# Setup phase rebalanced between ScalarE and VectorE: mixing-kernel split, evacuation of the aggregated weights, weight DMA queue, and the last tile's mid-transpose placement

A Trainium2 kernel in raw Bass, reviewed for correctness before it was run.

## The reference

~~~python
import numpy as np
import jax
import jax.numpy as jnp
def _softmax(x, axis=-1):
    return jax.nn.softmax(x, axis=axis)
def _gelu(x):
    return jax.nn.gelu(x, approximate=True)
def _silu(x):
    return jax.nn.silu(x)
def _sigmoid(x):
    return jax.nn.sigmoid(x)
def _layernorm(x, axis=-1, eps=1e-05):
    m = jnp.mean(x, axis=axis, keepdims=True)
    v = jnp.var(x, axis=axis, keepdims=True)
    return (x - m) / jnp.sqrt(v + eps)
def _scatter_add(tgt, idx, src, axis=0):
    return tgt.at[idx].add(src)
def _segment_sum(src, seg, n):
    return jax.ops.segment_sum(src, seg, n)
kernel_name = 'mk_adaln_ffn_d1_seqx_r4_8b305b'
def setup_inputs(seed: int=0):
    np.random.seed(seed)
    _w = jnp.asarray
    def _rec_inputs():
        import jax
        import jax.numpy as jnp
        _rk = jax.random.key(seed)
        x = -0.000125 + 0.9999 * jax.random.normal(jax.random.fold_in(_rk, 1), (128, 64, 1024), jnp.float32)
        _lenS = 64 - jax.random.randint(jax.random.fold_in(_rk, 7), (128,), 0, max(1, 64 // 4) + 1, jnp.int32)
        _lenS2 = 64 - jax.random.randint(jax.random.fold_in(_rk, 8), (128,), 0, max(1, 64 // 4) + 1, jnp.int32)
        cond_128 = 0.0061147 + 1.02565 * jax.random.normal(jax.random.fold_in(_rk, 11), (128, 128), jnp.float32)
        return (x, cond_128)
    x, cond_128 = _rec_inputs()
    def _L0_cond_setup():
        import jax, jax.numpy as jnp
        import numpy as np
        K = 8
        T = 1.0
        D_EMBD = 128
        IN_C = 64
        OUT_C = 64
        BS = 32
        H = 1024
        HID = 128
        key = jax.random.key(seed)
        ks = jax.random.split(key, 10)
        s = lambda fan_in: 1.0 / np.sqrt(fan_in)
        return {'x': jax.random.normal(ks[0], (BS, IN_C, H), dtype=jnp.float32), 'embedding': jax.random.normal(ks[1], (BS, D_EMBD), dtype=jnp.float32), 'W0': jax.random.normal(ks[2], (D_EMBD, HID), dtype=jnp.float32) * s(D_EMBD), 'b0': jnp.zeros((HID,), dtype=jnp.float32), 'W1': jax.random.normal(ks[3], (HID, HID), dtype=jnp.float32) * s(HID), 'b1': jnp.zeros((HID,), dtype=jnp.float32), 'W2': jax.random.normal(ks[4], (HID, K), dtype=jnp.float32) * s(HID), 'b2': jnp.zeros((K,), dtype=jnp.float32), 'weight': jax.random.normal(ks[5], (K, OUT_C, IN_C, 1), dtype=jnp.float32) * s(IN_C), 'bias_k': jax.random.normal(ks[6], (K, OUT_C), dtype=jnp.float32) * 0.1}
    _L0_cond_all = _L0_cond_setup()
    _L0_cond_in = {k: v for k, v in _L0_cond_all.items() if k in ('W0', 'b0', 'W1', 'b1', 'W2', 'b2', 'weight', 'bias_k')}
    del _L0_cond_all
    def _L0_ffn_setup():
        import jax, jax.numpy as jnp
        import numpy as np
        R = 16
        ALPHA = 32
        SCALING = ALPHA / R
        E = 8
        TOP_K = 2
        key = jax.random.key(seed)
        ks = jax.random.split(key, 5)
        B, S, D = (4, 512, 1024)
        x = jax.random.normal(ks[0], (B, S, D), dtype=jnp.float32)
        base_W = jax.random.normal(ks[1], (D, D), dtype=jnp.float32) * 0.02
        router_W = jax.random.normal(ks[2], (E, D), dtype=jnp.float32) * 0.02
        lora_A = jax.random.normal(ks[3], (E, D, R), dtype=jnp.float32) * 0.02
        lora_B = jax.random.normal(ks[4], (E, R, D), dtype=jnp.float32) * 0.02
        return {'x': x, 'base_W': base_W, 'router_W': router_W, 'lora_A': lora_A, 'lora_B': lora_B}
    _L0_ffn_all = _L0_ffn_setup()
    _L0_ffn_in = {k: v for k, v in _L0_ffn_all.items() if k in ('base_W', 'router_W', 'lora_A', 'lora_B')}
    del _L0_ffn_all
    return {'x': x, 'cond_128': cond_128, 'L0_cond_W0': _L0_cond_in['W0'], 'L0_cond_b0': _L0_cond_in['b0'], 'L0_cond_W1': _L0_cond_in['W1'], 'L0_cond_b1': _L0_cond_in['b1'], 'L0_cond_W2': _L0_cond_in['W2'], 'L0_cond_b2': _L0_cond_in['b2'], 'L0_cond_weight': _L0_cond_in['weight'], 'L0_cond_bias_k': _L0_cond_in['bias_k'], 'L0_ffn_base_W': _L0_ffn_in['base_W'], 'L0_ffn_router_W': _L0_ffn_in['router_W'], 'L0_ffn_lora_A': _L0_ffn_in['lora_A'], 'L0_ffn_lora_B': _L0_ffn_in['lora_B']}
def reference(x, cond_128, L0_cond_W0, L0_cond_b0, L0_cond_W1, L0_cond_b1, L0_cond_W2, L0_cond_b2, L0_cond_weight, L0_cond_bias_k, L0_ffn_base_W, L0_ffn_router_W, L0_ffn_lora_A, L0_ffn_lora_B):
    import jax
    import jax.numpy as jnp
    def _L0_cond_ref(x, embedding, W0, b0, W1, b1, W2, b2, weight, bias_k):
        import jax, jax.numpy as jnp
        import numpy as np
        K = 8
        T = 1.0
        D_EMBD = 128
        IN_C = 64
        OUT_C = 64
        BS = 32
        H = 1024
        HID = 128
        h = jax.nn.gelu(embedding @ W0 + b0, approximate=False)
        h = jax.nn.gelu(h @ W1 + b1, approximate=False)
        att = jax.nn.softmax((h @ W2 + b2) / T, axis=-1)
        agg_w = jnp.einsum('bk,koi->boi', att, weight[..., 0])
        agg_b = att @ bias_k
        out = jnp.einsum('boi,bih->boh', agg_w, x) + agg_b[:, :, None]
        return out
    def _L0_ffn_ref(x, base_W, router_W, lora_A, lora_B):
        import jax, jax.numpy as jnp
        import numpy as np
        R = 16
        ALPHA = 32
        SCALING = ALPHA / R
        E = 8
        TOP_K = 2
        base = jnp.einsum('bsd,od->bso', x, base_W)
        logits = jnp.einsum('bsd,ed->bse', x, router_W)
        probs = jax.nn.softmax(logits.astype(jnp.float32), axis=-1)
        top_vals, top_idx = jax.lax.top_k(probs, TOP_K)
        rw = top_vals / jnp.sum(top_vals, axis=-1, keepdims=True)
        w_dense = jnp.sum(jax.nn.one_hot(top_idx, E, dtype=rw.dtype) * rw[..., None], axis=-2).astype(x.dtype)
        mid = jnp.einsum('bsd,edr->bser', x, lora_A)
        mid = mid * w_dense[..., None]
        inc = jnp.einsum('bser,erd->bsd', mid, lora_B)
        return base + inc * SCALING
    x = x + _L0_ffn_ref(_L0_cond_ref(x, cond_128, L0_cond_W0, L0_cond_b0, L0_cond_W1, L0_cond_b1, L0_cond_W2, L0_cond_b2, L0_cond_weight, L0_cond_bias_k), L0_ffn_base_W, L0_ffn_router_W, L0_ffn_lora_A, L0_ffn_lora_B)
    return x
_drawn_inputs = setup_inputs
def setup_inputs(seed=0):
    import zlib
    import numpy as np
    out = dict(_drawn_inputs(seed))
    spreads = {'L0_cond_b0': (0.0, 0.789), 'L0_cond_b1': (0.0, 0.468), 'L0_cond_b2': (0.0, 0.448)}
    factors = {}
    for name, (base, spread) in spreads.items():
        noise = np.random.default_rng([zlib.crc32(name.encode()), seed]).standard_normal(out[name].shape)
        drawn = base * np.exp(spread * noise) if base else spread * noise
        out[name] = jnp.asarray(drawn.astype(out[name].dtype))
    for name, factor in factors.items():
        out[name] = (out[name] * factor).astype(out[name].dtype)
    return out
~~~

## The kernel before

This version passed the check below.

~~~python
import concourse.bass as bass
from concourse import mybir
from contextlib import ExitStack
def adaln_ffn_kernel(nc, x, cond, w0, b0, w1, b1, w2, b2, weight, bias_k, base_w, router_w, lora_a, lora_b, out):
    f32, f32r = mybir.dt.float32, mybir.dt.float32r
    ALU, ACT, AX = mybir.AluOpType, mybir.ActivationFunctionType, mybir.AxisListType
    B, C, D = x.shape
    P = 128
    PAR = P // C
    NT = B // PAR
    NC = D // P
    K = weight.shape[0]
    E, _, R = lora_a.shape
    ER = E * R
    NW = D + ER + E
    GW = -(-NW // 3 // 4) * 4
    GROUPS = [(0, GW), (GW, 2 * GW), (2 * GW, NW)]
    SIDE = D - 2 * GW
    SCALING = 32 / 16
    BANK = 512
    HALF = NC // 2
    XR = 4
    TOP = 2
    OG = BANK // B
    NA = C // PAR // OG
    Q = 32
    W_AFTER_AGG = {2: 2, 4: 3, 6: 4}
    W_LATE = 2 + len(W_AFTER_AGG)
    MK = 4
    x_t = x.rearrange("(t b) c d -> t (b c) d", b=PAR)
    out_t = out.rearrange("(t b) c d -> t (b c) d", b=PAR)
    bias_dram = nc.dram_tensor("bias_rows", [NT, PAR * C], f32)
    ctx = ExitStack()
    with ctx:
        def sb(name, shape, dt=f32):
            return ctx.enter_context(nc.sbuf_tensor(name, shape, dt))
        def sem(name):
            return ctx.enter_context(nc.semaphore(name))
        w_hi = sb("w_hi", [P, NC, NW], f32r)
        w_lo = sb("w_lo", [P, NC, NW], f32r)
        lb_hi = sb("lb_hi", [ER, D], f32r)
        lb_lo = sb("lb_lo", [ER, D], f32r)
        agg = sb("agg", [P, NT, C])
        x_sb = sb("x_sb", [P, XR, D])
        bias_sb = sb("bias_sb", [P, XR, P])
        mix_w = sb("mix_w", [P, XR, P])
        y_sum = sb("y_sum", [P, 2, BANK])
        y_hi = sb("y_hi", [P, 2, D], f32r)
        y_lo = sb("y_lo", [P, 2, D], f32r)
        out_sb = sb("out_sb", [P, 2, D])
        logits = sb("logits", [P, E])
        neg_max = sb("neg_max", [P, 1])
        beats = sb("beats", [P, E, 2 * E])
        ties = sb("ties", [P, E, E])
        earlier = sb("earlier", [P, E, E])
        rank = sb("rank", [P, E])
        chosen = sb("chosen", [P, E])
        exps = sb("exps", [P, E])
        picked = sb("picked", [P, E])
        total = sb("total", [P, 1])
        inv_total = sb("inv_total", [P, 1])
        gate = sb("gate", [P, E])
        mid = sb("mid", [P, ER])
        mid_hi = sb("mid_hi", [ER, P], f32r)
        mid_lo = sb("mid_lo", [ER, P], f32r)
        w_stage = sb("w_stage", [P, D // P, D])
        la_raw = sb("la_raw", [P, NC, E, R])
        lb_raw = out_sb[:, 0, :]
        rw_raw = out_sb[0:E, 1, :]
        mixk_raw = x_sb[:, :, :].rearrange("p s d -> p (s d)")
        mixk = sb("mixk", [P, C * C], f32r)
        att_rep = sb("att_rep", [P, P])
        att_parts = sb("att_parts", [P, B], f32r)
        ident = sb("ident", [P, P])
        warm = sb("warm", [P, 1])
        cond_sb = sb("cond_sb", [P, P])
        cond_t = sb("cond_t", [P, P])
        w0_sb, w1_sb = sb("w0_sb", [P, P]), sb("w1_sb", [P, P])
        w2_sb = sb("w2_sb", [P, K])
        b0_sb, b1_sb = sb("b0_sb", [P, 1]), sb("b1_sb", [P, 1])
        b2_sb = sb("b2_sb", [P, K])
        h1, h2 = sb("h1", [P, P]), sb("h2", [P, P])
        att = sb("att", [P, K])
        att_nm = sb("att_nm", [P, 1])
        att_sum = sb("att_sum", [P, 1])
        att_t = sb("att_t", [K, B])
        bk_sb = sb("bk_sb", [K, C])
        bias_rows = sb("bias_rows_sb", [B, C])
        acc = [[ctx.enter_context(nc.psum_tensor(f"acc{s}{h}", [P, BANK], f32)) for h in range(3)] for s in range(2)]
        y_ps = [ctx.enter_context(nc.psum_tensor(f"y_ps{h}", [P, BANK], f32)) for h in range(2)]
        side = [acc[s][2] for s in range(2)]
        MID = slice(SIDE, SIDE + ER)
        mid_ps = y_ps[1][:, 0:P]
        cond_in, mix_in, bk_in, rw_in, la_in, lb_in = (sem(n) for n in (
            "cond_in", "mix_in", "bk_in", "rw_in", "la_in", "lb_in"))
        mlp_in = [sem(f"mlp_in{n}") for n in range(3)]
        w_in = [sem(f"w_in{s}") for s in range(D // P)]
        zeros_set, consts_set = sem("zeros_set"), sem("consts_set")
        cond_on_pe, cond_t_ready = sem("cond_on_pe"), sem("cond_t_ready")
        mlp_mm, mlp_act, att_step, att_exp = sem("mlp_mm"), sem("mlp_act"), sem("att_step"), sem("att_exp")
        att_tr, att_t_ready, bias_mm, bias_ready, bias_out = (sem(n) for n in (
            "att_tr", "att_t_ready", "bias_mm", "bias_ready", "bias_out"))
        w_tr, w_hi_set, w_lo_set = sem("w_tr"), sem("w_hi_set"), sem("w_lo_set")
        rw_tr, rw_hi_set, rw_lo_set = sem("rw_tr"), sem("rw_hi_set"), sem("rw_lo_set")
        la_hi_set, la_lo_set, lb_hi_set, lb_lo_set = (sem(n) for n in (
            "la_hi_set", "la_lo_set", "lb_hi_set", "lb_lo_set"))
        mixk_zero, mixk_hi_set, mixk_set, att_hi_set, att_lo_set = (sem(n) for n in (
            "mixk_zero", "mixk_hi_set", "mixk_set", "att_hi_set", "att_lo_set"))
        agg_mm, agg_taken = sem("agg_mm"), sem("agg_taken")
        x_in = [sem(f"x_in{s}") for s in range(XR)]
        mix_w_in = [sem(f"mix_w_in{s}") for s in range(XR)]
        MIX_W = 16 * (PAR + 1)
        mixed, y_sum_ready, y_hi_ready, y_lo_ready = (sem(n) for n in (
            "mixed", "y_sum_ready", "y_hi_ready", "y_lo_ready"))
        main_done, route_step, exps_ready, mid_tr, mid_hi_ready, mid_lo_ready = (sem(n) for n in (
            "main_done", "route_step", "exps_ready", "mid_tr", "mid_hi_ready", "mid_lo_ready"))
        up_done, out_ready = sem("up_done"), sem("out_ready")
        out_stored = [sem(f"out_stored{s}") for s in range(2)]
        ROUTE = 12
        def from_tile(t, n):
            return t >= n if isinstance(t, int) else True
        def before_tile(t, n):
            return t < n if isinstance(t, int) else True
        def over_tiles(eng, body):
            for t in range(XR):
                body(t, t)
            with eng.Fori(1, NT // XR - 1) as i:
                for k in range(XR):
                    body(i * XR + k, k)
            for t in range(NT - XR, NT):
                body(t, t % XR)
        block = ctx.enter_context(nc.Block())
        @block.sync
        def _(sp):
            sp.dma_start(cond_sb[:, :], cond).then_inc(cond_in, 16)
            sp.dma_start(w0_sb[:, :], w0).then_inc(mlp_in[0], 16)
            sp.dma_start(b0_sb[:, :], b0.rearrange("(p a) -> p a", a=1)).then_inc(mlp_in[0], 16)
            sp.dma_start(w1_sb[:, :], w1).then_inc(mlp_in[1], 16)
            sp.dma_start(b1_sb[:, :], b1.rearrange("(p a) -> p a", a=1)).then_inc(mlp_in[1], 16)
            sp.dma_start(w2_sb[:, :], w2).then_inc(mlp_in[2], 16)
            sp.dma_start(b2_sb[:, :], b2.partition_broadcast(P)).then_inc(mlp_in[2], 16)
            sp.dma_start(bk_sb[:, :], bias_k).then_inc(bk_in, 16)
            for g in range(D // P):
                sp.dma_start(w_stage[:, g, :], base_w[g * P:(g + 1) * P, :]).then_inc(w_in[g], 16)
            for c in range(NC):
                sp.dma_start(la_raw[:, c, :, :],
                             lora_a[:, c * P:(c + 1) * P, :].rearrange("e p r -> p e r")).then_inc(la_in, 16)
            sp.dma_start(lb_raw[:, :], lora_b.rearrange("e r d -> (e r) d")).then_inc(lb_in, 16)
            sp.dma_start(rw_raw[:, :], router_w).then_inc(rw_in, 16)
            def mixing_weights(t, k):
                for b in range(PAR):
                    part = slice(b * C, (b + 1) * C)
                    sp.dma_start(mix_w[part, k, part], agg[part, t, :]).then_inc(mix_w_in[k], 16)
                sp.dma_start(bias_sb[:, k, :], bias_dram[t, :].partition_broadcast(P)).then_inc(mix_w_in[k], 16)
            def load(t, k):
                sp.wait_ge(out_ready, 3 * (t - XR) + 3)
                sp.dma_start(x_sb[:, k, :], x_t[t, :, :]).then_inc(x_in[k], 16)
                mixing_weights(t, k)
            sp.wait_ge(mixk_set, MK)
            sp.dma_start(x_sb[:, 0, :], x_t[0, :, :]).then_inc(x_in[0], 16)
            sp.wait_ge(bias_ready, 1)
            sp.dma_start(bias_dram.rearrange("t (b c) -> (t b) c", b=PAR), bias_rows[:, :]).then_inc(bias_out, 16)
            sp.wait_ge(bias_out, 16)
            sp.wait_ge(agg_taken, PAR * PAR * NA)
            sp.wait_ge(zeros_set, 4)
            mixing_weights(0, 0)
            for k in range(1, XR):
                sp.dma_start(x_sb[:, k, :], x_t[k, :, :]).then_inc(x_in[k], 16)
                mixing_weights(k, k)
            with sp.Fori(1, NT // XR) as i:
                for k in range(XR):
                    load(i * XR + k, k)
        @block.gpsimd
        def _(pool):
            nc.gpsimd.memset(ident[:, :], 0.0).then_inc(zeros_set, 1)
            nc.gpsimd.memset(earlier[:, :, :], 1.0).then_inc(zeros_set, 1)
            pool.wait_ge(zeros_set, 2)
            nc.gpsimd.affine_select(out=ident[:, :], in_=ident[:, :], compare_op=ALU.not_equal, fill=1.0,
                                    base=0, pattern=[[-1, P]], channel_multiplier=1).then_inc(consts_set, 1)
            nc.gpsimd.affine_select(out=earlier[:, :, :], in_=earlier[:, :, :], compare_op=ALU.is_gt, fill=0.0,
                                    base=0, pattern=[[1, E], [-1, E]], channel_multiplier=0).then_inc(consts_set, 1)
            nc.gpsimd.memset(mixk_raw[:, C * C // 2:], 0.0).then_inc(mixk_zero, 1)
            nc.gpsimd.memset(att_rep[:, :], 0.0).then_inc(zeros_set, 1)
            nc.gpsimd.memset(mix_w[:, :, :], 0.0).then_inc(zeros_set, 1)
            pool.wait_ge(la_hi_set, 1)
            nc.gpsimd.tensor_tensor(w_lo[:, :, D:D + ER], la_raw[:, :, :, :].rearrange("p c e r -> p c (e r)"),
                                    w_hi[:, :, D:D + ER].bitcast(f32), ALU.subtract).then_inc(la_lo_set, 1)
            pool.wait_ge(lb_hi_set, 1)
            nc.gpsimd.tensor_tensor(lb_lo[:, :], lb_raw[:, :], lb_hi[:, :].bitcast(f32),
                                    ALU.subtract).then_inc(lb_lo_set, 1)
        @block.tensor
        def _(pe):
            def transpose_w(g):
                pe.wait_ge(w_in[g], 16)
                for h in range(2):
                    if g >= 2:
                        pe.wait_ge(w_lo_set, 2 * (g - 2) + h + 1)
                    for j in range(HALF):
                        c = h * HALF + j
                        last = nc.tensor.transpose(acc[g % 2][h][:, j * P:(j + 1) * P],
                                                   w_stage[:, g, c * P:(c + 1) * P], ident[:, :])
                    last.then_inc(w_tr, 1)
            def mixing_kernels(n):
                pe.wait_ge(mixk_set, n * MK // NA + 1)
                if n >= 2:
                    pe.wait_ge(agg_taken, PAR * PAR * (n - 1))
                for j in range(OG):
                    o = (OG * n + j) * PAR * C
                    last = nc.tensor.matmul(y_ps[n % 2][:, j * B:(j + 1) * B], mixk[:, o:o + PAR * C],
                                            att_parts[:, :], start=True, stop=True)
                last.then_inc(agg_mm, 1)
            pe.wait_ge(consts_set, 2)
            pe.wait_ge(cond_in, 16)
            nc.tensor.transpose(side[0][:, 0:P], cond_sb[:, :], ident[:, :]).then_inc(cond_on_pe, 1)
            pe.wait_ge(cond_t_ready, 1)
            pe.wait_ge(mlp_in[0], 32)
            nc.tensor.matmul(side[1][:, 0:P], w0_sb[:, :], cond_t[:, :], start=True, stop=True).then_inc(mlp_mm, 1)
            pe.wait_ge(mlp_act, 1)
            pe.wait_ge(mlp_in[1], 32)
            nc.tensor.matmul(side[0][:, 0:P], w1_sb[:, :], h1[:, :], start=True, stop=True).then_inc(mlp_mm, 1)
            pe.wait_ge(mlp_act, 2)
            pe.wait_ge(mlp_in[2], 32)
            nc.tensor.matmul(side[1][:, 0:K], h2[:, :], w2_sb[:, :], start=True, stop=True).then_inc(mlp_mm, 1)
            transpose_w(0)
            pe.wait_ge(att_step, 4)
            nc.tensor.transpose(side[0][:, 0:B], att_rep[:, :], ident[:, :]).then_inc(att_tr, 1)
            transpose_w(1)
            pe.wait_ge(bk_in, 16)
            pe.wait_ge(att_t_ready, 1)
            pe.wait_ge(att_lo_set, 2)
            nc.tensor.matmul(side[0][:, 0:C], att_t[:, :], bk_sb[:, :], start=True, stop=True).then_inc(bias_mm, 1)
            for n in range(NA):
                mixing_kernels(n)
                if n in W_AFTER_AGG:
                    transpose_w(W_AFTER_AGG[n])
            for g in range(W_LATE, D // P - 1):
                transpose_w(g)
            pe.wait_ge(rw_in, 16)
            for c in range(NC):
                last = nc.tensor.transpose(side[1][:, c * E:(c + 1) * E], rw_raw[:, c * P:(c + 1) * P],
                                           ident[0:E, 0:E])
            last.then_inc(rw_tr, 1)
            def mix_chunk(t, k, c):
                h, j = c // HALF, c % HALF
                if c == 0:
                    pe.wait_ge(x_in[k], (t - k) * (16 // XR) + 16)
                    pe.wait_ge(mix_w_in[k], (t - k) * (MIX_W // XR) + MIX_W)
                if j == 0:
                    if isinstance(t, int) and t == 0:
                        pe.wait_ge(agg_taken, PAR * PAR * NA)
                    else:
                        pe.wait_ge(y_sum_ready, 2 * (t - 1) + h + 1)
                    if h == 1 and from_tile(t, 2):
                        pe.wait_ge(mid_hi_ready, t - 1)
                        pe.wait_ge(mid_lo_ready, t - 1)
                last = nc.tensor.matmul(y_ps[h][:, j * P:(j + 1) * P], x_sb[:, k, c * P:(c + 1) * P], mix_w[:, k, :],
                                        start=True, stop=True)
                if j == HALF - 1:
                    last.then_inc(mixed, 1)
            def main_chunk(t, k, c):
                if c % HALF == 0:
                    pe.wait_ge(y_hi_ready, 2 * t + c // HALF + 1)
                    pe.wait_ge(y_lo_ready, 2 * t + c // HALF + 1)
                if c == 0 and from_tile(t, 2):
                    pe.wait_ge(out_ready, 3 * (t - 2) + 3)
                last = main_products(k, c, range(3))
                if c == NC - 1:
                    last.then_inc(main_done, 1)
            def main_products(k, c, groups):
                s = k % 2
                for y, w, first, final in ((y_hi, w_hi, True, False), (y_hi, w_lo, False, False),
                                           (y_lo, w_hi, False, True)):
                    for g in groups:
                        a, z = GROUPS[g]
                        last = nc.tensor.matmul(acc[s][g][:, 0:z - a], y[:, s, c * P:(c + 1) * P], w[:, c, a:z],
                                                start=(c == 0 and first), stop=(c == NC - 1 and final))
                return last
            def transpose_mid(t, k):
                pe.wait_ge(route_step, ROUTE * t + ROUTE)
                pe.wait_ge(y_sum_ready, 2 * min(t + 1, NT - 1) + 2 if isinstance(t, int) else 2 * t + 4)
                nc.tensor.transpose(mid_ps, mid[:, :], ident[:, :]).then_inc(mid_tr, 1)
            def up(t, k):
                pe.wait_ge(mid_hi_ready, t + 1)
                pe.wait_ge(mid_lo_ready, t + 1)
                for g in range(3):
                    up_group(k, g)
            def up_group(k, g):
                a, z = GROUPS[g][0], min(GROUPS[g][1], D)
                for m, w, final in ((mid_hi, lb_hi, False), (mid_hi, lb_lo, False), (mid_lo, lb_hi, True)):
                    last = nc.tensor.matmul(acc[k % 2][g][:, 0:z - a], m[:, :], w[:, a:z], start=False, stop=final,
                                            skip_group_check=True)
                last.then_inc(up_done, 1)
            for c in range(NC):
                mix_chunk(0, 0, c)
            transpose_w(D // P - 1)
            pe.wait_ge(w_hi_set, 2 * NC)
            pe.wait_ge(w_lo_set, 2 * NC)
            pe.wait_ge(rw_hi_set, 1)
            pe.wait_ge(rw_lo_set, 1)
            pe.wait_ge(la_lo_set, 1)
            pe.wait_ge(lb_lo_set, 1)
            def tile(t, k):
                if isinstance(t, int) and t == NT - 1:
                    return last_tile(t, k)
                for c in range(NC):
                    main_chunk(t, k, c)
                    mix_chunk(t + 1, (k + 1) % XR, c)
                    if c == 2 and from_tile(t, 1):
                        transpose_mid(t - 1, (k - 1) % XR)
                    if c == 4 and from_tile(t, 1):
                        up(t - 1, (k - 1) % XR)
            def last_tile(t, k):
                pe.wait_ge(out_ready, 3 * (t - 2) + 3)
                for g in (2, 1, 0):
                    for c in range(NC):
                        if g == 2 and c % HALF == 0:
                            pe.wait_ge(y_hi_ready, 2 * t + c // HALF + 1)
                            pe.wait_ge(y_lo_ready, 2 * t + c // HALF + 1)
                        last = main_products(k, c, (g,))
                        if g == 2 and c == NC - 1:
                            last.then_inc(main_done, 1)
                            transpose_mid(t - 1, (k - 1) % XR)
                        if g == 1 and c == HALF:
                            up(t - 1, (k - 1) % XR)
                        if g == 0 and c == HALF:
                            transpose_mid(t, k)
                    if g == 0:
                        pe.wait_ge(mid_hi_ready, t + 1)
                        pe.wait_ge(mid_lo_ready, t + 1)
                        for u in (2, 1, 0):
                            up_group(k, u)
            over_tiles(pe, tile)
        @block.scalar
        def _(act):
            nc.scalar.activation(warm[:, :], nc.const_aps.tensor(0.0, (P, 1)), ACT.Gelu)
            act.wait_ge(mixk_zero, 2)
            for q in range(P // Q):
                act.dma_start(mixk_raw[q * Q:q * Q + K, :],
                              weight.rearrange("k o i a -> k (o i a)")).then_inc(mix_in, 16)
            def take_w(g):
                for h in range(2):
                    act.wait_ge(w_tr, 2 * g + h + 1)
                    nc.scalar.activation(w_hi[:, h * HALF:(h + 1) * HALF, g * P:(g + 1) * P],
                                         acc[g % 2][h][:, :].rearrange("p (c n) -> p c n", c=HALF),
                                         ACT.Copy).then_inc(w_hi_set, 1)
            act.wait_ge(mlp_mm, 1)
            nc.scalar.activation(h1[:, :], side[1][:, 0:P], ACT.Gelu, bias=b0_sb[:, :]).then_inc(mlp_act, 1)
            act.wait_ge(mlp_mm, 2)
            nc.scalar.activation(h2[:, :], side[0][:, 0:P], ACT.Gelu, bias=b1_sb[:, :]).then_inc(mlp_act, 1)
            nc.scalar.activation(warm[:, :], nc.const_aps.tensor(0.0, (P, 1)), ACT.Exp)
            act.wait_ge(att_step, 2)
            nc.scalar.activation(exps[:, :], att[:, :], ACT.Exp, bias=att_nm[:, :],
                                 accum_out=att_sum[:, :]).then_inc(att_exp, 1)
            take_w(0)
            act.wait_ge(att_tr, 1)
            nc.scalar.activation(att_parts[:, :], side[0][:, 0:B], ACT.Copy).then_inc(att_hi_set, 1)
            take_w(1)
            def take_agg(n):
                act.wait_ge(agg_mm, n + 1)
                for o in range(PAR):
                    for b in range(PAR):
                        src = y_ps[n % 2][o * C:(o + 1) * C, :].rearrange("i (j t b) -> i b t j", j=OG, b=PAR)
                        dst = agg[b * C:(b + 1) * C, :, :].rearrange("i t (n j o) -> i n o t j", j=OG, o=PAR)
                        nc.scalar.copy(dst[:, n, o, :, :], src[:, b, :, :]).then_inc(agg_taken, 1)
            for n in range(NA):
                take_agg(n)
                if n in W_AFTER_AGG:
                    take_w(W_AFTER_AGG[n])
            act.wait_ge(la_in, 16 * NC)
            nc.scalar.activation(w_hi[:, :, D:D + ER], la_raw[:, :, :, :].rearrange("p c e r -> p c (e r)"),
                                 ACT.Copy).then_inc(la_hi_set, 1)
            act.wait_ge(lb_in, 16)
            nc.scalar.activation(lb_hi[:, :], lb_raw[:, :], ACT.Copy).then_inc(lb_hi_set, 1)
            for g in range(W_LATE, D // P - 1):
                take_w(g)
            act.wait_ge(rw_tr, 1)
            nc.scalar.activation(w_hi[:, :, D + ER:NW], side[1][:, 0:NC * E].rearrange("p (c e) -> p c e", c=NC),
                                 ACT.Copy).then_inc(rw_hi_set, 1)
            def split_y(t, k, h):
                act.wait_ge(y_sum_ready, 2 * t + h + 1)
                if from_tile(t, 2):
                    act.wait_ge(main_done, t - 1)
                nc.scalar.activation(y_hi[:, k % 2, h * BANK:(h + 1) * BANK], y_sum[:, h, :],
                                     ACT.Copy).then_inc(y_hi_ready, 1)
            def exponents(t, k):
                act.wait_ge(route_step, ROUTE * t + 2)
                nc.scalar.activation(exps[:, :], logits[:, :], ACT.Exp, bias=neg_max[:, :]).then_inc(exps_ready, 1)
            def split_mid(t, k):
                act.wait_ge(mid_tr, t + 1)
                if from_tile(t, 1):
                    act.wait_ge(up_done, 3 * t)
                nc.scalar.activation(mid_hi[:, :], mid_ps, ACT.Copy).then_inc(mid_hi_ready, 1)
            split_y(0, 0, 0)
            take_w(D // P - 1)
            def tile(t, k):
                if from_tile(t, 1):
                    exponents(t - 1, (k - 1) % XR)
                split_y(t, k, 1)
                if from_tile(t, 1):
                    split_mid(t - 1, (k - 1) % XR)
                if before_tile(t, NT - 1):
                    split_y(t + 1, (k + 1) % XR, 0)
                if isinstance(t, int) and t == NT - 1:
                    exponents(t, k)
                if from_tile(t, 1):
                    store(t - 1, (k - 1) % XR)
            def store(t, k):
                act.wait_ge(out_ready, 3 * t + 3)
                act.dma_start(out_t[t, :, :], out_sb[:, k % 2, :]).then_inc(out_stored[k % 2], 16)
            over_tiles(act, tile)
            split_mid(NT - 1, (NT - 1) % XR)
            for n, g in enumerate((2, 1, 0)):
                a, z = GROUPS[g][0], min(GROUPS[g][1], D)
                act.wait_ge(out_ready, 3 * (NT - 1) + n + 1)
                act.dma_start(out_t[NT - 1, :, a:z], out_sb[:, (NT - 1) % 2, a:z]).then_inc(out_stored[1], 16)
            act.wait_ge(out_stored[0], 16 * (NT // 2))
            act.wait_ge(out_stored[1], 16 * (NT // 2 - 1 + 3))
        @block.vector
        def _(dve):
            def take_w(g):
                for h in range(2):
                    dve.wait_ge(w_hi_set, 2 * g + h + 1)
                    w = (slice(None), slice(h * HALF, (h + 1) * HALF), slice(g * P, (g + 1) * P))
                    nc.vector.tensor_tensor(w_lo[w], acc[g % 2][h][:, :].rearrange("p (c n) -> p c n", c=HALF),
                                            w_hi[w].bitcast(f32), ALU.subtract).then_inc(w_lo_set, 1)
            nc.vector.memset(mixk_raw[:, :C * C // 2], 0.0).then_inc(mixk_zero, 1)
            dve.wait_ge(cond_on_pe, 1)
            nc.vector.tensor_copy(cond_t[:, :], side[0][:, 0:P]).then_inc(cond_t_ready, 1)
            dve.wait_ge(mlp_mm, 3)
            nc.vector.tensor_tensor(att[:, :], side[1][:, 0:K], b2_sb[:, :], ALU.add).then_inc(att_step, 1)
            dve.wait_ge(att_step, 1)
            nc.vector.tensor_reduce(att_nm[:, :], att[:, :], AX.X, ALU.max, negate=True).then_inc(att_step, 1)
            dve.wait_ge(att_exp, 1)
            nc.vector.reciprocal(att_sum[:, :], att_sum[:, :]).then_inc(att_step, 1)
            dve.wait_ge(att_step, 3)
            dve.wait_ge(zeros_set, 3)
            nc.vector.tensor_scalar(att_rep[:, :].rearrange("b (q k) -> b q k", k=Q)[:, :, 0:K],
                                    exps[:, :].unsqueeze(1).broadcast_to([B, P // Q, K]), att_sum[:, :], None,
                                    ALU.mult).then_inc(att_step, 1)
            def split_mixk(m):
                cols = slice(m * C * C // MK, (m + 1) * C * C // MK)
                nc.vector.tensor_copy(mixk[:, cols], mixk_raw[:, cols]).then_inc(mixk_hi_set, 1)
                dve.wait_ge(mixk_hi_set, m + 1)
                nc.vector.tensor_tensor(mixk[2 * Q:, cols], mixk_raw[2 * Q:, cols], mixk[2 * Q:, cols].bitcast(f32),
                                        ALU.subtract).then_inc(mixk_set, 1)
            dve.wait_ge(mix_in, 16 * P // Q)
            split_mixk(0)
            dve.wait_ge(att_hi_set, 1)
            nc.vector.tensor_copy(att_t[:, :], side[0][0:K, 0:B]).then_inc(att_t_ready, 1)
            for q in (1, 3):
                rows = slice(q * Q, (q + 1) * Q)
                nc.vector.tensor_tensor(att_parts[rows, :], side[0][rows, 0:B], att_parts[rows, :].bitcast(f32),
                                        ALU.subtract).then_inc(att_lo_set, 1)
            take_w(0)
            dve.wait_ge(bias_mm, 1)
            nc.vector.tensor_copy(bias_rows[:, :], side[0][:, 0:C]).then_inc(bias_ready, 1)
            split_mixk(1)
            take_w(1)
            split_mixk(2)
            take_w(2)
            split_mixk(3)
            for g in range(3, D // P - 1):
                take_w(g)
            dve.wait_ge(rw_hi_set, 1)
            rw = (slice(None), slice(None), slice(D + ER, NW))
            nc.vector.tensor_tensor(w_lo[rw], side[1][:, 0:NC * E].rearrange("p (c e) -> p c e", c=NC),
                                    w_hi[rw].bitcast(f32), ALU.subtract).then_inc(rw_lo_set, 1)
            def add_bias(t, k, h):
                if h == 0:
                    dve.wait_ge(mix_w_in[k], (t - k) * (MIX_W // XR) + MIX_W)
                dve.wait_ge(mixed, 2 * t + h + 1)
                nc.vector.tensor_tensor(y_sum[:, h, :].rearrange("p (c r) -> p c r", c=HALF),
                                        y_ps[h][:, :].rearrange("p (c r) -> p c r", c=HALF),
                                        bias_sb[:, k, :].unsqueeze(1).broadcast_to([P, HALF, P]),
                                        ALU.add).then_inc(y_sum_ready, 1)
            def split_y(t, k, h):
                dve.wait_ge(y_hi_ready, 2 * t + h + 1)
                cols = slice(h * BANK, (h + 1) * BANK)
                nc.vector.tensor_tensor(y_lo[:, k % 2, cols], y_sum[:, h, :], y_hi[:, k % 2, cols].bitcast(f32),
                                        ALU.subtract).then_inc(y_lo_ready, 1)
            def route_logits(t, k):
                dve.wait_ge(main_done, t + 1)
                nc.vector.tensor_copy(logits[:, :], side[k % 2][:, SIDE + ER:SIDE + ER + E]).then_inc(route_step, 1)
                dve.wait_ge(route_step, ROUTE * t + 1)
                nc.vector.tensor_reduce(neg_max[:, :], logits[:, :], AX.X, ALU.max, negate=True).then_inc(route_step, 1)
            def route_choice(t, k):
                other = logits[:, :].unsqueeze(1).broadcast_to([P, E, E])
                own = logits[:, :].unsqueeze(2).broadcast_to([P, E, E])
                nc.vector.tensor_tensor(beats[:, :, 0:E], other, own, ALU.is_gt).then_inc(route_step, 1)
                nc.vector.tensor_tensor(ties[:, :, :], other, own, ALU.is_equal).then_inc(route_step, 1)
                dve.wait_ge(route_step, ROUTE * t + 4)
                nc.vector.tensor_tensor(beats[:, :, E:2 * E], ties[:, :, :], earlier[:, :, :],
                                        ALU.mult).then_inc(route_step, 1)
                dve.wait_ge(route_step, ROUTE * t + 5)
                nc.vector.tensor_reduce(rank[:, :], beats[:, :, :], AX.X, ALU.add).then_inc(route_step, 1)
                dve.wait_ge(route_step, ROUTE * t + 6)
                nc.vector.tensor_scalar(chosen[:, :], rank[:, :], float(TOP), None, ALU.is_lt).then_inc(route_step, 1)
            def route_weigh(t, k):
                dve.wait_ge(route_step, ROUTE * t + 7)
                dve.wait_ge(exps_ready, t + 1)
                nc.vector.tensor_tensor(picked[:, :], exps[:, :], chosen[:, :], ALU.mult).then_inc(route_step, 1)
                dve.wait_ge(route_step, ROUTE * t + 8)
                nc.vector.tensor_reduce(total[:, :], picked[:, :], AX.X, ALU.add).then_inc(route_step, 1)
                dve.wait_ge(route_step, ROUTE * t + 9)
                nc.vector.reciprocal(inv_total[:, :], total[:, :]).then_inc(route_step, 1)
                dve.wait_ge(route_step, ROUTE * t + 10)
                nc.vector.tensor_scalar(gate[:, :], picked[:, :], inv_total[:, :], SCALING,
                                        ALU.mult, ALU.mult).then_inc(route_step, 1)
                dve.wait_ge(route_step, ROUTE * t + 11)
                if from_tile(t, 1):
                    dve.wait_ge(mid_tr, t)
                nc.vector.tensor_tensor(mid[:, :].rearrange("p (e r) -> p e r", e=E),
                                        side[k % 2][:, MID].rearrange("p (e r) -> p e r", e=E),
                                        gate[:, :].unsqueeze(2).broadcast_to([P, E, R]),
                                        ALU.mult).then_inc(route_step, 1)
            def split_mid(t, k):
                dve.wait_ge(mid_hi_ready, t + 1)
                nc.vector.tensor_tensor(mid_lo[:, :], mid_ps, mid_hi[:, :].bitcast(f32),
                                        ALU.subtract).then_inc(mid_lo_ready, 1)
            def add_x(t, k, groups=(0, 1, 2)):
                if from_tile(t, 2):
                    dve.wait_ge(out_stored[k % 2], 8 * (t - k % 2))
                for n, g in enumerate(groups):
                    a, z = GROUPS[g][0], min(GROUPS[g][1], D)
                    dve.wait_ge(up_done, 3 * t + n + 1)
                    nc.vector.tensor_tensor(out_sb[:, k % 2, a:z], acc[k % 2][g][:, 0:z - a], x_sb[:, k, a:z],
                                            ALU.add).then_inc(out_ready, 1)
            add_bias(0, 0, 0)
            split_y(0, 0, 0)
            take_w(D // P - 1)
            def tile(t, k):
                if from_tile(t, 1):
                    route_logits(t - 1, (k - 1) % XR)
                add_bias(t, k, 1)
                if from_tile(t, 1):
                    route_choice(t - 1, (k - 1) % XR)
                    route_weigh(t - 1, (k - 1) % XR)
                split_y(t, k, 1)
                if from_tile(t, 1):
                    split_mid(t - 1, (k - 1) % XR)
                if before_tile(t, NT - 1):
                    add_bias(t + 1, (k + 1) % XR, 0)
                    split_y(t + 1, (k + 1) % XR, 0)
                if isinstance(t, int) and t == NT - 1:
                    route_logits(t, k)
                    route_choice(t, k)
                    route_weigh(t, k)
                if from_tile(t, 1):
                    add_x(t - 1, (k - 1) % XR)
            over_tiles(dve, tile)
            last = (NT - 1, (NT - 1) % XR)
            split_mid(*last)
            add_x(*last, groups=(2, 1, 0))
    return nc
_INS = ['x', 'cond_128', 'L0_cond_W0', 'L0_cond_b0', 'L0_cond_W1', 'L0_cond_b1', 'L0_cond_W2', 'L0_cond_b2',
        'L0_cond_weight', 'L0_cond_bias_k', 'L0_ffn_base_W', 'L0_ffn_router_W', 'L0_ffn_lora_A', 'L0_ffn_lora_B']
def kernel(**inputs):
    import numpy as np
    import concourse.bacc as bacc
    from concourse.bass_utils import run_bass_kernel_spmd
    nc = bacc.Bacc("TRN2", target_bir_lowering=False, num_devices=1)
    arrays, args = {}, []
    for name in _INS:
        a = np.ascontiguousarray(inputs[name])
        arrays[f"in_{name}"] = a
        args.append(nc.dram_tensor(f"in_{name}", a.shape, mybir.dt.from_np(a.dtype), kind="ExternalInput").ap())
    shape = inputs['x'].shape
    args.append(nc.dram_tensor("out", shape, mybir.dt.float32, kind="ExternalOutput").ap())
    adaln_ffn_kernel(nc, *args)
    r = run_bass_kernel_spmd(nc, [arrays], core_ids=[0])
    return r.results[0]["out"]
~~~

## The change

The change shortens the setup before the first tile by sharing work between two engines. ScalarE takes the high-part rounding of three of the four `mixk` pieces. VectorE takes the `o == 1` half of every odd aggregation block out of PSUM. The `weight` DMAs move from the ScalarE queue to SP behind the first `base_w` row block, and the `base_w` transposes are interleaved one aggregation step earlier. In the last tile, the transpose of the previous tile's `mid` and its up-projection move later, so TensorE has matmuls to run while routing finishes.

~~~diff
--- before.py
+++ after.py
@@ -23,10 +23,11 @@
     TOP = 2
     OG = BANK // B
     NA = C // PAR // OG
     Q = 32
-    W_AFTER_AGG = {2: 2, 4: 3, 6: 4}
+    W_AFTER_AGG = {1: 2, 3: 3, 5: 4}
     W_LATE = 2 + len(W_AFTER_AGG)
+    MIXK_AFTER_AGG = {0: 3}
     MK = 4
     x_t = x.rearrange("(t b) c d -> t (b c) d", b=PAR)
     out_t = out.rearrange("(t b) c d -> t (b c) d", b=PAR)
     bias_dram = nc.dram_tensor("bias_rows", [NT, PAR * C], f32)
@@ -128,8 +129,15 @@
                 for k in range(XR):
                     body(i * XR + k, k)
             for t in range(NT - XR, NT):
                 body(t, t % XR)
+        def mixk_piece(m):
+            return slice(m * C * C // MK, (m + 1) * C * C // MK)
+        def take_agg(copy, n, o):
+            for b in range(PAR):
+                src = y_ps[n % 2][o * C:(o + 1) * C, :].rearrange("i (j t b) -> i b t j", j=OG, b=PAR)
+                dst = agg[b * C:(b + 1) * C, :, :].rearrange("i t (n j o) -> i n o t j", j=OG, o=PAR)
+                copy(dst[:, n, o, :, :], src[:, b, :, :]).then_inc(agg_taken, 1)
         block = ctx.enter_context(nc.Block())
         @block.sync
         def _(sp):
             sp.dma_start(cond_sb[:, :], cond).then_inc(cond_in, 16)
@@ -141,8 +149,13 @@
             sp.dma_start(b2_sb[:, :], b2.partition_broadcast(P)).then_inc(mlp_in[2], 16)
             sp.dma_start(bk_sb[:, :], bias_k).then_inc(bk_in, 16)
             for g in range(D // P):
                 sp.dma_start(w_stage[:, g, :], base_w[g * P:(g + 1) * P, :]).then_inc(w_in[g], 16)
+                if g == 0:
+                    sp.wait_ge(mixk_zero, 2)
+                    for q in range(P // Q):
+                        sp.dma_start(mixk_raw[q * Q:q * Q + K, :],
+                                     weight.rearrange("k o i a -> k (o i a)")).then_inc(mix_in, 16)
             for c in range(NC):
                 sp.dma_start(la_raw[:, c, :, :],
                              lora_a[:, c * P:(c + 1) * P, :].rearrange("e p r -> p e r")).then_inc(la_in, 16)
             sp.dma_start(lb_raw[:, :], lora_b.rearrange("e r d -> (e r) d")).then_inc(lb_in, 16)
@@ -318,10 +331,11 @@
                             pe.wait_ge(y_lo_ready, 2 * t + c // HALF + 1)
                         last = main_products(k, c, (g,))
                         if g == 2 and c == NC - 1:
                             last.then_inc(main_done, 1)
+                        if g == 1 and c == 1:
                             transpose_mid(t - 1, (k - 1) % XR)
-                        if g == 1 and c == HALF:
+                        if g == 1 and c == 5:
                             up(t - 1, (k - 1) % XR)
                         if g == 0 and c == HALF:
                             transpose_mid(t, k)
                     if g == 0:
@@ -332,12 +346,8 @@
             over_tiles(pe, tile)
         @block.scalar
         def _(act):
             nc.scalar.activation(warm[:, :], nc.const_aps.tensor(0.0, (P, 1)), ACT.Gelu)
-            act.wait_ge(mixk_zero, 2)
-            for q in range(P // Q):
-                act.dma_start(mixk_raw[q * Q:q * Q + K, :],
-                              weight.rearrange("k o i a -> k (o i a)")).then_inc(mix_in, 16)
             def take_w(g):
                 for h in range(2):
                     act.wait_ge(w_tr, 2 * g + h + 1)
                     nc.scalar.activation(w_hi[:, h * HALF:(h + 1) * HALF, g * P:(g + 1) * P],
@@ -353,18 +363,22 @@
                                  accum_out=att_sum[:, :]).then_inc(att_exp, 1)
             take_w(0)
             act.wait_ge(att_tr, 1)
             nc.scalar.activation(att_parts[:, :], side[0][:, 0:B], ACT.Copy).then_inc(att_hi_set, 1)
+            def mixk_high(m):
+                nc.scalar.activation(mixk[:, mixk_piece(m)], mixk_raw[:, mixk_piece(m)],
+                                     ACT.Copy).then_inc(mixk_hi_set, 1)
+            act.wait_ge(mix_in, 16 * P // Q)
+            mixk_high(1)
             take_w(1)
-            def take_agg(n):
+            mixk_high(2)
+            for n in range(NA):
                 act.wait_ge(agg_mm, n + 1)
-                for o in range(PAR):
-                    for b in range(PAR):
-                        src = y_ps[n % 2][o * C:(o + 1) * C, :].rearrange("i (j t b) -> i b t j", j=OG, b=PAR)
-                        dst = agg[b * C:(b + 1) * C, :, :].rearrange("i t (n j o) -> i n o t j", j=OG, o=PAR)
-                        nc.scalar.copy(dst[:, n, o, :, :], src[:, b, :, :]).then_inc(agg_taken, 1)
-            for n in range(NA):
-                take_agg(n)
+                take_agg(nc.scalar.copy, n, 0)
+                if n % 2 == 0:
+                    take_agg(nc.scalar.copy, n, 1)
+                if n in MIXK_AFTER_AGG:
+                    mixk_high(MIXK_AFTER_AGG[n])
                 if n in W_AFTER_AGG:
                     take_w(W_AFTER_AGG[n])
             act.wait_ge(la_in, 16 * NC)
             nc.scalar.activation(w_hi[:, :, D:D + ER], la_raw[:, :, :, :].rearrange("p c e r -> p c (e r)"),
@@ -436,31 +450,37 @@
             dve.wait_ge(zeros_set, 3)
             nc.vector.tensor_scalar(att_rep[:, :].rearrange("b (q k) -> b q k", k=Q)[:, :, 0:K],
                                     exps[:, :].unsqueeze(1).broadcast_to([B, P // Q, K]), att_sum[:, :], None,
                                     ALU.mult).then_inc(att_step, 1)
-            def split_mixk(m):
-                cols = slice(m * C * C // MK, (m + 1) * C * C // MK)
-                nc.vector.tensor_copy(mixk[:, cols], mixk_raw[:, cols]).then_inc(mixk_hi_set, 1)
+            def mixk_low(m):
+                cols = mixk_piece(m)
                 dve.wait_ge(mixk_hi_set, m + 1)
                 nc.vector.tensor_tensor(mixk[2 * Q:, cols], mixk_raw[2 * Q:, cols], mixk[2 * Q:, cols].bitcast(f32),
                                         ALU.subtract).then_inc(mixk_set, 1)
             dve.wait_ge(mix_in, 16 * P // Q)
-            split_mixk(0)
+            nc.vector.tensor_copy(mixk[:, mixk_piece(0)], mixk_raw[:, mixk_piece(0)]).then_inc(mixk_hi_set, 1)
+            mixk_low(0)
             dve.wait_ge(att_hi_set, 1)
             nc.vector.tensor_copy(att_t[:, :], side[0][0:K, 0:B]).then_inc(att_t_ready, 1)
             for q in (1, 3):
                 rows = slice(q * Q, (q + 1) * Q)
                 nc.vector.tensor_tensor(att_parts[rows, :], side[0][rows, 0:B], att_parts[rows, :].bitcast(f32),
                                         ALU.subtract).then_inc(att_lo_set, 1)
+            mixk_low(1)
             take_w(0)
+            mixk_low(2)
             dve.wait_ge(bias_mm, 1)
             nc.vector.tensor_copy(bias_rows[:, :], side[0][:, 0:C]).then_inc(bias_ready, 1)
-            split_mixk(1)
             take_w(1)
-            split_mixk(2)
-            take_w(2)
-            split_mixk(3)
-            for g in range(3, D // P - 1):
+            for n in range(NA):
+                if n % 2 == 1:
+                    dve.wait_ge(agg_mm, n + 1)
+                    take_agg(nc.vector.tensor_copy, n, 1)
+                if n in MIXK_AFTER_AGG:
+                    mixk_low(MIXK_AFTER_AGG[n])
+                if n in W_AFTER_AGG:
+                    take_w(W_AFTER_AGG[n])
+            for g in range(W_LATE, D // P - 1):
                 take_w(g)
             dve.wait_ge(rw_hi_set, 1)
             rw = (slice(None), slice(None), slice(D + ER, NW))
             nc.vector.tensor_tensor(w_lo[rw], side[1][:, 0:NC * E].rearrange("p (c e) -> p c e", c=NC),
~~~

## The check

The check is the build for the chip, then a run in the instruction-level simulator with its race detector on. The run must end, and the outputs must be finite and agree with the reference within bounds. The ways it can end:

A. it passes
B. a data race: two accesses to the same memory (SBUF, PSUM or DRAM) that nothing orders, a PSUM bank conflict among them
C. a semaphore race: a wait that different increments can meet, or an increment or clear that is not ordered with a wait and can change what the wait sees
D. deadlock or hang: instructions wait on each other for ever, whether the build finds the cycle, the simulator stops, or the run times out
E. NaN or inf turns up in an output or on the way
F. wrong values: finite, but they differ from the reference by more than the check allows
G. a read of memory that was never written or still holds another tile's data, or an access out of bounds
H. the build refuses the kernel: no space, an operand or instruction that the hardware rules do not allow, or a check of the builder such as low-precision accumulation
I. the chip stops the program with an error

## The review, before the run

**Aggregation banks `y_ps[0]` and `y_ps[1]` (least trusted).** TensorE refills bank `n % 2` after `pe.wait_ge(agg_taken, PAR * PAR * (n - 1))`. Before the change, only ScalarE incremented `agg_taken`, four times per block in order. The value 4(n-1) therefore meant that blocks 0..n-2 had been read.

Now odd blocks receive two increments from ScalarE and two from VectorE on the same counter. The total is still 32, so the waits for `PAR * PAR * NA` hold. The partial waits are the problem.

- n=2 needs 4. VectorE's first increments follow `mixk_low(3)`. That waits for `mixk_high(3)`, which ScalarE issues after all four copies of block 0. This wait is closed.
- n=3 needs 8, meant as 4 (block 0) + 2 + 2 (block 1). ScalarE does not wait for VectorE's half of block 1. After `take_agg(nc.scalar.copy, 1, 0)` it does `take_w(2)`, then waits `agg_mm >= 3`. `mixing_kernels(2)` supplies that after `agg_taken >= 4`. ScalarE alone then reaches 4+2+2 = 8 with half of block 2. TensorE may overwrite `y_ps[1]` while VectorE still has rows 64..127 of block 1 to read.
- n=4 needs 12, and the reverse can happen. VectorE may take block 3 once `agg_mm >= 4`, which does not require block 2 to be drained. 4+4+2 from ScalarE's first half of block 2, plus 2 from VectorE's block 3, gives 12 while ScalarE's `(2, 1)` is outstanding.

Nothing else closes these. `transpose_w(2)` and `transpose_w(3)` wait on `w_in[g]`, raised by the `base_w` DMAs, and on `w_lo_set` up to 2 and 4, which are `take_w(0)` and `take_w(1)`. `mixk_set` reaches its last value before VectorE's first evacuation. Likely timing gives the intended order, so values may come out right, but the waits do not prove it.

**`mixk_hi_set`.** The same pattern appears earlier. VectorE increments it for piece 0 and ScalarE for pieces 1 to 3. `mixk_low(0)` waits for 1 to cover VectorE's own copy of piece 0. ScalarE's `mixk_high(1)` waits on `att_tr` and `mix_in`, neither of which follows that copy, so its increment can supply the 1. The Trainium skill's VectorE page says that program order alone does not make a same-engine read-after-write safe. Later thresholds 2, 3 and 4 are sound once piece 0 has landed.

**Shared bank reads.** ScalarE reads rows 0..63 and VectorE rows 64..127 of one bank, unordered. These are different quadrants, which the skill's PSUM page reports as clean. In `agg` the two write interleaved columns (`o` innermost), with no shared element.

**Checked and safe.**
- `mix_in`: four DMAs of 16 from SP, and both consumers wait for 64. SP's `mixk_zero >= 2` comes from two memsets that do not depend on SP.
- `x_sb` aliasing: SP loads x after `mixk_set >= 4`. Each low split follows its high split, so ScalarE's reads of `mixk_raw` are covered.
- Piece index: blocks 0–1 use piece 0, 2–3 piece 1, and so on; `n * MK // NA + 1` matches.
- `acc` reuse: `transpose_w(g)` waits for `w_lo_set` 2(g-2)+h+1, and `take_w` order on VectorE is still 0..6.
- Progress: the interleaved TensorE, ScalarE and VectorE orders have no cycle; `mixk_low(3)` needs only block 0.
- Last tile: `transpose_mid(62)` at g=1, c=1 and `up(62)` at c=5 both precede `transpose_mid(63)`. `up` waits for both `mid` splits, so `mid_ps` is free. `main_done` is still raised at the end of g=2.
- Operands: `tensor_copy` from fp32 PSUM to fp32 SBUF with matching [64, 64, 4] views is legal. Numerics are unchanged.

In the previous version, shared counters such as `mixk_zero` were awaited at full count. This version breaks that rule twice.

A 10%, B 13%, C 71%, D 2%, E 0.5%, F 1%, G 0.5%, H 1.5%, I 0.5%

Forecast: C

## The result

The version failed with a semaphore race.

~~~text
SemaphoreRace: Activation (I-1797) increments semaphore 141:mixk_hi_set from 1 to 2 and is not ordered after DVE (I-2133)'s wait for it >= 1, which can be met by DVE (I-2131) (incremented it to 1) and also by this update: on hardware the wait may pass after either.
~~~

## The repair

A later version passed the same check. Against the failing version:

~~~diff
--- before.py
+++ after.py
@@ -107,7 +107,7 @@
             "la_hi_set", "la_lo_set", "lb_hi_set", "lb_lo_set"))
         mixk_zero, mixk_hi_set, mixk_set, att_hi_set, att_lo_set = (sem(n) for n in (
             "mixk_zero", "mixk_hi_set", "mixk_set", "att_hi_set", "att_lo_set"))
-        agg_mm, agg_taken = sem("agg_mm"), sem("agg_taken")
+        agg_mm, agg_act, agg_dve = sem("agg_mm"), sem("agg_act"), sem("agg_dve")
         x_in = [sem(f"x_in{s}") for s in range(XR)]
         mix_w_in = [sem(f"mix_w_in{s}") for s in range(XR)]
         MIX_W = 16 * (PAR + 1)
@@ -132,11 +132,15 @@
                 body(t, t % XR)
         def mixk_piece(m):
             return slice(m * C * C // MK, (m + 1) * C * C // MK)
-        def take_agg(copy, n, o):
+        def agg_out(eng, n):
+            eng.wait_ge(agg_act, PAR * (n + (n + 1) // 2))
+            if n > 1:
+                eng.wait_ge(agg_dve, PAR * (n // 2))
+        def take_agg(copy, n, o, taken):
             for b in range(PAR):
                 src = y_ps[n % 2][o * C:(o + 1) * C, :].rearrange("i (j t b) -> i b t j", j=OG, b=PAR)
                 dst = agg[b * C:(b + 1) * C, :, :].rearrange("i t (n j o) -> i n o t j", j=OG, o=PAR)
-                copy(dst[:, n, o, :, :], src[:, b, :, :]).then_inc(agg_taken, 1)
+                copy(dst[:, n, o, :, :], src[:, b, :, :]).then_inc(taken, 1)
         block = ctx.enter_context(nc.Block())
         @block.sync
         def _(sp):
@@ -174,7 +178,7 @@
             sp.wait_ge(bias_ready, 1)
             sp.dma_start(bias_dram.rearrange("t (b c) -> (t b) c", b=PAR), bias_rows[:, :]).then_inc(bias_out, 16)
             sp.wait_ge(bias_out, 16)
-            sp.wait_ge(agg_taken, PAR * PAR * NA)
+            agg_out(sp, NA)
             sp.wait_ge(zeros_set, 4)
             mixing_weights(0, 0)
             for k in range(1, XR):
@@ -216,7 +220,7 @@
             def mixing_kernels(n):
                 pe.wait_ge(mixk_set, n * MK // NA + 1)
                 if n >= 2:
-                    pe.wait_ge(agg_taken, PAR * PAR * (n - 1))
+                    agg_out(pe, n - 1)
                 for j in range(OG):
                     o = (OG * n + j) * PAR * C
                     last = nc.tensor.matmul(y_ps[n % 2][:, j * B:(j + 1) * B], mixk[:, o:o + PAR * C],
@@ -260,7 +264,7 @@
                     pe.wait_ge(mix_w_in[k], (t - k) * (MIX_W // XR) + MIX_W)
                 if j == 0:
                     if isinstance(t, int) and t == 0:
-                        pe.wait_ge(agg_taken, PAR * PAR * NA)
+                        agg_out(pe, NA)
                     else:
                         pe.wait_ge(y_sum_ready, 2 * (t - 1) + h + 1)
                     if h == 1 and from_tile(t, 2):
@@ -361,21 +365,22 @@
             act.wait_ge(att_step, 2)
             nc.scalar.activation(exps[:, :], att[:, :], ACT.Exp, bias=att_nm[:, :],
                                  accum_out=att_sum[:, :]).then_inc(att_exp, 1)
-            take_w(0)
-            act.wait_ge(att_tr, 1)
-            nc.scalar.activation(att_parts[:, :], side[0][:, 0:B], ACT.Copy).then_inc(att_hi_set, 1)
             def mixk_high(m):
                 nc.scalar.activation(mixk[:, mixk_piece(m)], mixk_raw[:, mixk_piece(m)],
                                      ACT.Copy).then_inc(mixk_hi_set, 1)
             act.wait_ge(mix_in, 16 * P // Q)
+            mixk_high(0)
+            take_w(0)
+            act.wait_ge(att_tr, 1)
+            nc.scalar.activation(att_parts[:, :], side[0][:, 0:B], ACT.Copy).then_inc(att_hi_set, 1)
             mixk_high(1)
             take_w(1)
             mixk_high(2)
             for n in range(NA):
                 act.wait_ge(agg_mm, n + 1)
-                take_agg(nc.scalar.copy, n, 0)
+                take_agg(nc.scalar.copy, n, 0, agg_act)
                 if n % 2 == 0:
-                    take_agg(nc.scalar.copy, n, 1)
+                    take_agg(nc.scalar.copy, n, 1, agg_act)
                 if n in MIXK_AFTER_AGG:
                     mixk_high(MIXK_AFTER_AGG[n])
                 if n in W_AFTER_AGG:
@@ -456,8 +461,6 @@
                 dve.wait_ge(mixk_hi_set, m + 1)
                 nc.vector.tensor_tensor(mixk[2 * Q:, cols], mixk_raw[2 * Q:, cols], mixk[2 * Q:, cols].bitcast(f32),
                                         ALU.subtract).then_inc(mixk_set, 1)
-            dve.wait_ge(mix_in, 16 * P // Q)
-            nc.vector.tensor_copy(mixk[:, mixk_piece(0)], mixk_raw[:, mixk_piece(0)]).then_inc(mixk_hi_set, 1)
             mixk_low(0)
             dve.wait_ge(att_hi_set, 1)
             nc.vector.tensor_copy(att_t[:, :], side[0][0:K, 0:B]).then_inc(att_t_ready, 1)
@@ -474,7 +477,7 @@
             for n in range(NA):
                 if n % 2 == 1:
                     dve.wait_ge(agg_mm, n + 1)
-                    take_agg(nc.vector.tensor_copy, n, 1)
+                    take_agg(nc.vector.tensor_copy, n, 1, agg_dve)
                 if n in MIXK_AFTER_AGG:
                     mixk_low(MIXK_AFTER_AGG[n])
                 if n in W_AFTER_AGG:
~~~

## Why

In the failing version `mixk_hi_set` has two writers. VectorE rounds piece 0 and increments it:

`nc.vector.tensor_copy(mixk[:, mixk_piece(0)], mixk_raw[:, mixk_piece(0)]).then_inc(mixk_hi_set, 1)`

ScalarE rounds pieces 1 to 3 in `mixk_high` and increments the same semaphore. `mixk_low(0)` then waits with `dve.wait_ge(mixk_hi_set, m + 1)`, that is, for 1. The 1 is meant to say that piece 0 has been written. The semaphore cannot say which engine supplied it.

The instructions in the message can be placed from the code. VectorE increments this semaphore at one place only, so DVE (I-2131) is the copy of piece 0. The only wait for 1 is in `mixk_low(0)`, which is DVE (I-2133). ScalarE increments in the order of pieces 1, 2, 3, so its update from 1 to 2 is `mixk_high(1)`.

In the simulated run the copy came first: VectorE took the value to 1 and ScalarE took it to 2. The complaint is about the order that was also allowed. Before `mixk_high(1)`, ScalarE's nearest waits are on `w_tr` in `take_w(0)`, on `att_tr`, and on `mix_in`. `att_tr` follows `att_step` 4, which VectorE raises before the copy of piece 0. `w_tr` 1 and 2 come from `transpose_w(0)`, which waits on no VectorE increment placed after the copy. `mix_in` comes from DMAs. So ScalarE may raise 0 to 1 while the copy is unfinished, and the wait passes. The subtraction then reads `mixk[2 * Q:, cols]` before the copy is known to have landed, and writes its result over the same range.

The version before the change was sound here: `split_mixk` did all four copies on VectorE, so value m + 1 always meant piece m.

The repair leaves one writer. It deletes VectorE's copy and adds `mixk_high(0)` on ScalarE, so the four increments come from one engine in piece order. VectorE's own `dve.wait_ge(mix_in, 16 * P // Q)` can go, because `mixk_high(0)` follows ScalarE's `mix_in` wait and VectorE waits for its increment. This is a cure, since the wait for 1 now has one possible source. Placing `mixk_high(0)` ahead of `take_w(0)` settles when piece 0 is ready; by the same argument this race would also be gone with `mixk_high(0)` at any place after ScalarE's `mix_in` wait and before `mixk_high(1)`, which is not run.

The split of `agg_taken` into `agg_act` and `agg_dve` has nothing to do with this message. It removes a second fault of the same kind, found by counting: block 0 gives 4, ScalarE's half of block 1 gives 2, and half of block 2 gives 2. ScalarE alone then meets the wait for 8 while VectorE's half of block 1 may be unread. `agg_out` asks for each engine's share: 6 and 2 for two blocks, 24 and 8 for all eight. No printed run reports `agg_taken`. What the check would have said with only the `mixk_hi_set` lines repaired is not run.

The move of the `weight` DMAs to SP and the new places of `transpose_mid` and `up` in the last tile stay in the passing version.

## On a chip

It can do harm: the tool says that on hardware the wait may pass after either increment, and the Trainium skill's VectorE page states that a VectorE instruction reading what the previous one wrote can see stale data without a semaphore between them, so low parts of `mixk` piece 0 could be wrong with no error raised. No chip run is shown, and how often ScalarE would actually finish first is not settled.

## The review in hindsight

The forecast was right, and the `mixk_hi_set` paragraph describes the reported race exactly: the wait for 1 in `mixk_low(0)`, VectorE's own copy as the intended source, and `mixk_high(1)` able to supply the 1. The deciding step was asking, for each wait, which engines' increments can reach its value, and then checking that nothing ScalarE waits on follows the copy.

There is one point of order and one small omission. The review put its least trust in `agg_taken` and treated `mixk_hi_set` second, though it comes earlier in the code and was what the tool reported. Its list of ScalarE's waits before `mixk_high(1)`, "waits on `att_tr` and `mix_in`", leaves out `w_tr` from `take_w(0)`; that wait does not follow the copy either, so the conclusion stands.

The `agg_taken` counts, 4+2+2 = 8 and the case of 12, hold up against the code, and the repair splits that semaphore by engine. No run printed above confirms that part by itself.

## What to carry to other kernels

When work on one counter is shared between engines, list for every intermediate threshold which increments can add up to it. If another engine's later increment can stand in for the one that is meant, the wait does not prove that the meant work is done, even when the run happens in the intended order. A semaphore per engine removes this confusion between engines; still check that the increments of each one complete in the order its thresholds assume, which DMAs issued from one engine need not do. A wait for the full total can still hold while the partial ones do not.
